# A change to a kernel

A Trainium2 kernel in raw Bass. Each change is traced through the code before it is run; then its result is given, and at the end why.

## The inputs

The reference program's inputs, by name, type and shape:

~~~text
x: float32 [32, 128, 256]
ctx_1024: float32 [32, 128, 256]
g_xattn: float32 [1]
g_ffn: float32 [1]
L0_xattn_Wi: float32 [256, 256]
L0_xattn_bi: float32 [256]
L0_xattn_Wg: float32 [256, 256]
L0_xattn_bg: float32 [256]
L0_xattn_A: float32 [256, 256]
L0_xattn_Bm: float32 [256, 256]
L0_xattn_Wo: float32 [256, 256]
L0_xattn_bo: float32 [256]
L0_xattn_decay: float32 [1, 16, 1]
L0_ffn_W1: float32 [1024, 256]
L0_ffn_b1: float32 [1024]
L0_ffn_W2: float32 [256, 1024]
L0_ffn_b2: float32 [256]
~~~

## The kernel

This version passes the check below. Parts that the changes do not touch are left out, as marked.

~~~python
import concourse.bass as bass
from concourse import mybir
from contextlib import ExitStack
def build(nc, x_in, x_rows_in, ctx_in, wsq_in, w1_in, w2_in, cols_in, rows_in, out):
    f32 = mybir.dt.float32
    f32r = mybir.dt.float32r
    f16 = mybir.dt.float16
    bf16 = mybir.dt.bfloat16
    i32 = mybir.dt.int32
    ALU = mybir.AluOpType
    ACT = mybir.ActivationFunctionType
    AX = mybir.AxisListType
    P = 128
    NC, _, TILES, D = x_in.shape
    K = D // P
    B = ctx_in.shape[3]
    T = ctx_in.shape[4]
    N = B * T
    F = w1_in.shape[2] // P
    PAIRS = F // 2
# ... lines 21 to 28 left out
    assert K == 2 and T * B * K <= 512 and TILES * P == N and F % 2 == 0 and NC % 2 == 0
    C_BI, C_BG, C_DECAY, C_B1 = 0, K, 2 * K, 3 * K
    C_GX, C_GF = 3 * K + F, 3 * K + F + 1
    NCOLS = 3 * K + F + 2
    WI, WG, BM, WA, WO = range(5)
    ctx = ExitStack()
    with ctx:
# ... lines 36 to 39 left out
        wsq = [sb(f"wsq{n}", [P, K, D]) for n in range(5)]
        wi_hi, wi_lo = sb("wi_hi", [P, K, D], f32r), sb("wi_lo", [P, K, D], f32r)
        wg_hi, wg_lo = sb("wg_hi", [P, K, D], f32r), sb("wg_lo", [P, K, D], f32r)
        bm_hi, bm_lo = sb("bm_hi", [P, K, D], f32r), sb("bm_lo", [P, K, D], f32r)
        aw_hi, aw_lo = sb("aw_hi", [P, K, D], f32r), sb("aw_lo", [P, K, D], f32r)
        a_hi, a_lo = sb("a_hi", [P, K, D], f16), sb("a_lo", [P, K, D], f16)
        wo_hi, wo_lo = sb("wo_hi", [P, K, D], f16), sb("wo_lo", [P, K, D], f16)
        w1_raw, w2_raw = sb("w1_raw", [P, K, F * P]), sb("w2_raw", [P, F, D])
        w1_q, w2_q = sb("w1_q", [P, K, F * P], bf16), sb("w2_q", [P, F, D], bf16)
        w_abs, unused = sb("w_abs", [P, 4, F * D // 2]), sb("unused", [P, 1])
        w_round = sb("w_round", [P, 2 * F * D])
        whole_up, whole_down = sb("whole_up", [P, 1]), sb("whole_down", [P, 1])
        cols = sb("cols", [P, NCOLS])
        rows = sb("rows", [P, 2, D])
        bo_g, b2_g = sb("bo_g", [P, D]), sb("b2_g", [P, D])
        b1_s = sb("b1_s", [P, F])
# ... lines 56 to 59 left out
        tops = sb("tops", [P, 3])
# ... lines 61 to 69 left out
        S_A, S_CH, I_CH, S_WO, S_X, S_H = (sc[:, n:n + 1] for n in range(6))
        gates = sb("gates", [P, 2])
        gate_sc = sb("gate_sc", [P, 2])
        gsum = sb("gsum", [P, 4])
# ... lines 74 to 80 left out
        keep = sb("keep", [P, K, B, T + 1])
# ... lines 82 to 90 left out
        inp_hi, inp_lo = sb("inp_hi", [P, K, N], f32r), sb("inp_lo", [P, K, N], f32r)
# ... lines 92 to 105 left out
        h_hi, h_lo = sb("h_hi", [P, F, N], f16), sb("h_lo", [P, F, N], f16)
        y = sb("y", [P, 2, TILES, D])
        end_hi, end_lo = sb("end_hi", [P, F, N], f16), sb("end_lo", [P, F, N], f16)
# ... lines 109 to 111 left out
        ret_ps, inp_ps = bank("ret_ps"), bank("inp_ps")
        hid_ps = [bank("hid_ps0"), bank("hid_ps1")]
        y_ps, att_ps = bank("y_ps"), bank("att_ps")
        cols_in_s, rows_in_s = sem("cols_in_s"), sem("rows_in_s")
        wsq_in_s = [sem(f"wsq_in{n}") for n in range(5)]
# ... lines 117 to 124 left out
        dve_prep = sem("dve_prep")
        act_prep = sem("act_prep")
        pool_prep = sem("pool_prep")
# ... lines 128 to 133 left out
        inp_sum, inp_set, inp_hi_set, inp_lo_set = sem("inp_sum"), sem("inp_set"), sem("inp_hi_set"), sem("inp_lo_set")
        gate_sum, gate_set = sem("gate_sum"), sem("gate_set")
# ... lines 136 to 164 left out
        def split(q):
            return upto(q) - 1
# ... lines 167 to 184 left out
        CHUNK, NEXT_CHUNK, THIRD, FOURTH = (0, 0), (0, 1), (0, 2), (0, 3)
        HIDDEN_SLOTS = (0, 1, 2, 4)
        LAST, NEXT = (0, NC - 1), (0, NC - 2)
        PAR = (NC - 1) % 2
        END_ATT, END_T, END_Y = (ret_ps, att_ps), (inp_ps, pre_ps[1 - PAR]), (inp_ps, ret_ps)
        FIRST_T, FIRST_INP = (ret_ps, att_ps), (inp_ps, hid_ps[0])
        FIRST_GATE, FIRST_PRE = (ret_ps, att_ps), (pre_ps[0], y_ps)
        HALF = T // TILES
        def rows_of(t):
            return slice(t * P, (t + 1) * P)
        def quarter(w, n):
            size = F * D // QUARTERS
            return w[:, :, :].rearrange("p k n -> p (k n)")[:, n * size:(n + 1) * size]
        def round_of(n):
            size = F * D // QUARTERS
            return w_round[:, n * size:(n + 1) * size]
        def step_cols(j):
            return slice(j * B, (j + 1) * B)
        QUARTERS = 4
# ... lines 204 to 210 stand in the diff
        WHOLES = [n for at in WHOLE_AT.values() for n in at]
        adone = {name: n + 1 for n, name in enumerate(APREP)}
        block = ctx.enter_context(nc.Block())
        @block.sync
        def _(sp):
            def load_norm(q):
                if exists(plus(q, -2)):
                    sp.wait_ge(xh1_set, upto(plus(q, -2)))
                    sp.wait_ge(squared, upto(plus(q, -2)))
                sp.dma_start(x_norm[:, q[1] % 2, :, :], x_rows_in[number(q)]).then_inc(x_norm_in[q[1] % 2], 16)
                sp.dma_start(cx[:, q[1] % 2, :, :, :], ctx_in[number(q)]).then_inc(cx_in[q[1] % 2], 16)
            sp.dma_start(x_norm[:, 0, 0, :], x_in[0][:, 0, :]).then_inc(early_x, 16)
            sp.dma_start(cx[:, 0, :, :, :], ctx_in[0]).then_inc(cx_in[0], 16)
            sp.dma_start(x_norm[:, 0, 1, :], x_in[0][:, 1, :]).then_inc(x_norm_in[0], 16)
            for n in (WA, WG, BM):
                sp.dma_start(wsq[n][:, :, :], wsq_in[n]).then_inc(wsq_in_s[n], 16)
# ... lines 227 to 234 left out
            def body(c):
                norm, project, chain, attend, ffn = stages(c)
# ... lines 237 to 254 left out
        def _(pool):
# ... lines 256 to 280 left out
            def whole_low(name, high, part, weight):
                pool.wait_ge(act_prep, adone[name])
                nc.gpsimd.tensor_tensor(part[:, :, :], wsq[weight][:, :, :], high[:, :, :].bitcast(f32),
                                        ALU.subtract).then_inc(pool_prep, 1)
# ... lines 285 to 294 left out
            whole_low("wi", wi_hi, wi_lo, WI)
            whole_low("wg", wg_hi, wg_lo, WG)
            pool.wait_ge(dve_prep, done["inv"])
            nc.gpsimd.tensor_scalar(S_WO, inv[:, 1:2], WEIGHT_TOP, None, ALU.mult)
            nc.gpsimd.tensor_scalar(S_X, inv[:, 2:3], HIDDEN_TOP / HIDDEN_SCALE, None, ALU.mult)
            nc.gpsimd.tensor_scalar(S_H, inv[:, 2:3], HIDDEN_TOP, None, ALU.mult).then_inc(pool_prep, 1)
            def body(c):
                norm, project, chain, attend, ffn = stages(c)
# ... lines 303 to 322 left out
                if chain and peeled != NC - 1:
                    if isinstance(c[0], int) and c[1] == 0:
                        pool.wait_ge(act_prep, adone["bo_b2"])
# ... lines 326 to 339 left out
        def _(act):
            act.dma_start(cols[:, :], cols_in).then_inc(cols_in_s, 16)
            act.dma_start(wsq[WI][:, :, :], wsq_in[WI]).then_inc(wsq_in_s[WI], 16)
            act.dma_start(wsq[WO][:, :, :], wsq_in[WO]).then_inc(wsq_in_s[WO], 16)
            act.wait_ge(const_set, 4)
            nc.scalar.activation(unused[:, :], ones[:, 0:1], ACT.Sigmoid)
            act.wait_ge(cols_in_s, 16)
            nc.scalar.activation(gates[:, :], cols[:, C_GX:C_GX + 2], ACT.Tanh).then_inc(act_prep, 1)
            def carry(q):
                act.wait_ge(r_set, upto(q))
                nc.scalar.copy(cx2[:, :, :, 0], r[:, :, :, T]).then_inc(r_carried, 1)
            def square(q):
                act.wait_ge(cx_in[q[1] % 2], landed(q))
                if exists(plus(q, -1)):
                    act.wait_ge(r_set, upto(plus(q, -1)))
                nc.scalar.activation(cx2[:, :, :, 1:T + 1], cx[:, q[1] % 2, :, :, :], ACT.Square).then_inc(squared, 1)
            act.wait_ge(dve_prep, done["zero"])
            for k in range(K):
                last = nc.scalar.activation(keep[:, k, :, 1:T + 1], keep[:, k, :, 1:T + 1], ACT.Identity,
# ... lines 359 to 364 stand in the diff
                                            accum_out=tops[:, n:n + 1])
            last.then_inc(act_prep, 1)
            def ret_high(q):
                act.wait_ge(ret_set, upto(q))
                nc.scalar.copy(ret_hi[:, :, :], ret[:, :, :]).then_inc(ret_hi_set, 1)
            def inp_out(q):
                act.wait_ge(inp_sum, upto(q))
                for m in range(K):
                    last = nc.scalar.activation(inp[:, m, :].rearrange("p (t b) -> p b t", t=T),
# ... lines 374 to 379 stand in the diff
                act.wait_ge(gate_sum, upto(q))
                for m in range(K):
                    last = nc.scalar.activation(gate[:, q[1] % 2, m, :], ret_ps[:, m * N:(m + 1) * N], ACT.Sigmoid,
                                                bias=cols[:, C_BG + m:C_BG + m + 1])
                last.then_inc(gate_set, 1)
            def first_inp(t):
                act.wait_ge((early_inp_sum, inp_sum)[t], 1)
                for m in range(K):
                    last = nc.scalar.activation(inp_first[:, m, rows_of(t)], FIRST_INP[t][:, m * P:(m + 1) * P], ACT.Identity,
                                                bias=cols[:, C_BI + m:C_BI + m + 1])
                last.then_inc((early_inp, inp_set)[t], 1)
            def first_scaled(t):
                act.wait_ge((early_inp_sum, inp_sum)[t], 1)
                act.wait_ge(dve_prep, done["bi_s"])
                for m in range(K):
                    last = nc.scalar.activation(inp_scaled[:, m, rows_of(t)], FIRST_INP[t][:, m * P:(m + 1) * P],
                                                ACT.Identity, bias=bi_s[:, m:m + 1], scale=S_CH)
                last.then_inc(early_scaled, 1)
            def first_gate(t):
                act.wait_ge((early_gate_sum, gate_sum)[t], 1)
                for m in range(K):
                    last = nc.scalar.activation(gate[:, 0, m, rows_of(t)], FIRST_GATE[t][:, m * P:(m + 1) * P],
                                                ACT.Sigmoid, bias=cols[:, C_BG + m:C_BG + m + 1])
                last.then_inc((early_gate, gate_set)[t], 1)
            def first_tanh(j):
                act.wait_ge(step_sum, j + 1)
                act.wait_ge(dve_prep, done["s_a"])
                sums = FIRST_PRE[j // HALF][:, 0:K * P].rearrange("p (k n) -> p k n", k=K)
                nc.scalar.activation(state[:, 0, :, step_cols(j)], sums[:, :, step_cols(j % HALF)],
                                     ACT.Tanh, scale=I_CH).then_inc(state_set, 1)
            def rest_high(q):
                act.wait_ge(rest_set, upto(q))
                nc.scalar.copy(rest_hi[:, :, :], rest[:, :, :]).then_inc(rest_hi_set, 1)
            def norm_apply(q):
                act.wait_ge(shifted1, upto(q) - (1 if q is NEXT_CHUNK else 2))
                act.wait_ge(xh1_t, upto(plus(q, -1)))
                act.wait_ge(x_norm_in[q[1] % 2], landed(q))
                for t in range(TILES):
                    last = nc.scalar.activation(xh1[:, t, :], x_norm[:, q[1] % 2, t, :], ACT.Identity,
                                                bias=shift1[:, t:t + 1], scale=rs1[:, t:t + 1])
                last.then_inc(xh1_set, 1)
# ... lines 421 to 436 left out
            def hidden_high(q, p):
                act.wait_ge(hid_set, upto(q, PAIRS, p + 1))
                nc.scalar.copy(h_hi[:, 2 * p:2 * p + 2, :], hid[:, p % 2, :, :]).then_inc(h_hi_set, 1)
# ... lines 440 to 444 left out
            def half_sum(n):
                w = (w1_raw[:, :, :].rearrange("p k n -> p (k n)") if n < 2 else
                     w2_raw[:, :, :].rearrange("p f n -> p (f n)"))
                act.wait_ge(w1_in_s[n] if n < 2 else w2_in_s, 16)
                size = F * D // 2
                return nc.scalar.activation(w_abs[:, n, :], w[:, n % 2 * size:(n % 2 + 1) * size], ACT.Abs,
                                            accum_out=gsum[:, n:n + 1])
            def scaled_high(high, weight, by):
                act.wait_ge(wsq_in_s[weight], 16)
                nc.scalar.mul(high[:, :, :], wsq[weight][:, :, :], by).then_inc(act_prep, 1)
            def whole(n):
                w, piece = n // QUARTERS, n % QUARTERS
                act.wait_ge(dve_prep, done["thr"])
                nc.scalar.activation(round_of(n), quarter((w1_raw, w2_raw)[w], piece), ACT.Identity,
                                     bias=whole_up[:, :], scale=per_mean[:, w:w + 1]).then_inc(rounded, 1)
            def ternary(n):
                w, piece = n // QUARTERS, n % QUARTERS
                act.wait_ge(rounded, WHOLES.index(n) + 1)
                nc.scalar.activation(quarter((w1_q, w2_q)[w], piece), round_of(n), ACT.Sign,
# ... lines 464 to 479 stand in the diff
            def end_normed_high(t):
                act.wait_ge(end_t, t + 1)
                nc.scalar.mul(xt_hi[:, PAR, :, rows_of(t)], END_T[t][:, 0:K * P].rearrange("p (k n) -> p k n", k=K),
                              S_X).then_inc(end_xt_hi, 1)
            def end_hidden(t, h):
                act.wait_ge(end_hid_sum, 2 * t + h + 1)
                if t == 0:
                    act.wait_ge(h_lo_set, upto(NEXT, PAIRS, PAIRS - 1 + h))
                else:
                    act.wait_ge(end_h_lo, h + 1)
                whole = hid[:, h, :, :].rearrange("p u n -> p (u n)")
                for u in range(4):
                    last = nc.scalar.activation(whole[:, u * P:(u + 1) * P], hid_ps[h][:, u * P:(u + 1) * P], ACT.Relu,
                                                bias=b1_s[:, 4 * h + u:4 * h + u + 1], scale=HIDDEN_SCALE)
                last.then_inc(end_hid, 1)
                act.wait_ge(end_hid, 2 * t + h + 1)
# ... lines 496 to 520 stand in the diff
                nc.scalar.mul(b2_g[:, :], rows[:, 1, :], gates[:, 1:2])
                nc.scalar.mul(bo_g[:, :], rows[:, 0, :], gates[:, 0:1]).then_inc(act_prep, 1)
                act.wait_ge(pool_prep, pdone["sc"])
                scaled_high(wo_hi, WO, S_WO)
            def prepare(j):
                for n in WHOLE_AT.get((1, j), ()):
                    whole(n)
                for n in SIGN_AT.get((1, j), ()):
                    ternary(n)
            def second():
                state_high(CHUNK)
                tanh_step(NEXT_CHUNK, 0)
                ret_high(THIRD)
                half_sum(1)
                tanh_step(NEXT_CHUNK, 1)
                half_sum(2)
                half_sum(3).then_inc(act_prep, 1)
# ... lines 538 to 543 stand in the diff
                tanh_step(NEXT_CHUNK, 4)
                gate_out(THIRD)
                prepare(4)
                tanh_step(NEXT_CHUNK, 5)
                rest_high(THIRD)
                carry(THIRD)
                square(FOURTH)
                prepare(5)
                tanh_step(NEXT_CHUNK, 6)
                normed_high(CHUNK)
                norm_apply(FOURTH)
                prepare(6)
                tanh_step(NEXT_CHUNK, 7)
                prepare(7)
            def body(c):
                norm, project, chain, attend, ffn = stages(c)
                peeled = c[1] if isinstance(c[0], int) else None
                if attend:
                    state_high(attend)
                for j in range(T):
                    if chain:
                        tanh_step(chain, j)
                    if j == 1 and project:
                        ret_high(project)
                    if j in HIDDEN_SLOTS and ffn:
                        hidden(ffn, HIDDEN_SLOTS.index(j))
                        hidden_high(ffn, HIDDEN_SLOTS.index(j))
                    if j == T // TILES and peeled == NC - 1:
# ... lines 572 to 577 stand in the diff
                        if norm:
                            carry(project)
                            square(norm)
                    if j == 6:
                        if project:
                            rest_high(project)
                        if attend:
                            normed_high(attend)
                        if norm:
                            norm_apply(norm)
                    for n in WHOLE_AT.get((peeled, j), ()):
                        whole(n)
                    for n in SIGN_AT.get((peeled, j), ()):
                        ternary(n)
            run(body, first, second)
            end_state_high(1)
            for p in (0, 1):
# ... lines 595 to 606 left out
        def _(dve):
            def prep(name, ins):
                ins.then_inc(dve_prep, 1)
                dve.wait_ge(dve_prep, done[name])
# ... lines 611 to 620 left out
            def norm_apply(q):
                dve.wait_ge(rstd1, upto(q))
                if exists(plus(q, -1)):
                    dve.wait_ge(xh1_t, upto(plus(q, -1)))
                for t in range(TILES):
                    last = nc.vector.tensor_scalar(xh1[:, t, :], x_norm[:, q[1] % 2, t, :], mv1[:, t, 0:1],
                                                   rs1[:, t:t + 1], ALU.subtract, ALU.mult)
                last.then_inc(xh1_set, 1)
            def scan(q):
                dve.wait_ge(squared, upto(q))
                if exists(plus(q, -1)):
                    dve.wait_ge(r_carried, upto(plus(q, -1)))
                nc.vector.tensor_tensor_scan(r[:, :, :, :].rearrange("p k b t -> p (k b t)"),
                                             keep[:, :, :, :].rearrange("p k b t -> p (k b t)"),
                                             cx2[:, :, :, :].rearrange("p k b t -> p (k b t)"),
                                             0.0, ALU.mult, ALU.add).then_inc(r_set, 1)
            def retain(q):
                dve.wait_ge(xh1_t, upto(q))
                dve.wait_ge(r_set, upto(q))
                nc.vector.tensor_tensor(ret[:, :, :].rearrange("p k (b t) -> p k b t", t=T),
                                        ret_ps[:, :].rearrange("p (k b t) -> p k b t", k=K, t=T),
                                        r[:, :, :, 1:T + 1], ALU.mult).then_inc(ret_set, 1)
            def ret_low(q):
                dve.wait_ge(ret_hi_set, split(q))
                nc.vector.tensor_tensor(ret_lo[:, :, :], ret[:, :, :], ret_hi[:, :, :].bitcast(f32),
                                        ALU.subtract).then_inc(ret_lo_set, 1)
            def inp_low(q):
                dve.wait_ge(inp_hi_set, split(q))
                nc.vector.tensor_tensor(inp_lo[:, :, :], inp[:, :, :], inp_hi[:, :, :].bitcast(f32),
                                        ALU.subtract).then_inc(inp_lo_set, 1)
# ... lines 651 to 655 left out
            def rest_low(q):
                dve.wait_ge(rest_hi_set, split(q))
# ... lines 658 to 761 left out
            def scaled_low(name, high, part, weight, by):
                dve.wait_ge(act_prep, adone[name])
                high = high[:, :, :] if high.dtype == f16 else high[:, :, :].bitcast(f32)
                prep(f"{name}_lo", nc.vector.scalar_tensor_tensor(out=part[:, :, :], in0=wsq[weight][:, :, :],
                                                                  scalar=by, in1=high, op0=ALU.mult,
                                                                  op1=ALU.subtract))
            def scan_half(k):
                return nc.vector.tensor_tensor_scan(r[:, k, :, :].rearrange("p b t -> p (b t)"),
                                                    keep[:, k, :, :].rearrange("p b t -> p (b t)"),
# ... lines 771 to 778 left out
                dve.wait_ge((early_rstd, rstd1)[t], 1)
                nc.vector.tensor_scalar(xh1[:, t, :], x_norm[:, 0, t, :], mv1[:, t, 0:1], rs1[:, t:t + 1],
                                        ALU.subtract, ALU.mult).then_inc((early_xh, xh1_set)[t], 1)
            def first_retain(t):
                dve.wait_ge((early_t, xh1_t)[t], 1)
                dve.wait_ge(r_set, 1)
                now = r[:, :, :, 1 + t * HALF:1 + (t + 1) * HALF].rearrange("p k b t -> p k t b")
                nc.vector.tensor_tensor(ret_first[:, :, rows_of(t)].rearrange("p k (t b) -> p k t b", b=B),
                                        FIRST_T[t][:, 0:K * P].rearrange("p (k t b) -> p k t b", k=K, b=B),
                                        now, ALU.mult).then_inc((early_ret, ret_set)[t], 1)
            def first_rest(t):
                dve.wait_ge((early_gate, gate_set)[t], 1)
                dve.wait_ge(early_scaled, t + 1)
                nc.vector.scalar_tensor_tensor(out=rest_first[:, :, rows_of(t)], in0=gate[:, 0, :, rows_of(t)], scalar=1.0,
                                               in1=inp_scaled[:, :, rows_of(t)], op0=ALU.subtract, op1=ALU.mult,
                                               reverse0=True).then_inc((early_rest, rest_set)[t], 1)
# ... lines 795 to 800 stand in the diff
            first_apply(0)
# ... lines 802 to 810 stand in the diff
            prep("top", nc.vector.tensor_scalar(pow2[:, :].bitcast(i32), top[:, :].bitcast(i32), 0x7F800000, None,
                                                ALU.bitwise_and))
            prep("inv", nc.vector.reciprocal(inv[:, :], pow2[:, :]))
            first_retain(1)
            prep("s_ch", nc.vector.tensor_scalar(S_CH, inv[:, 0:1], WEIGHT_TOP * STATE_SCALE, None, ALU.mult))
            nc.vector.tensor_scalar(bi_s[:, :], cols[:, C_BI:C_BI + K], S_CH, None, ALU.mult).then_inc(dve_prep, 1)
            nc.vector.tensor_scalar(I_CH, pow2[:, 0:1], 1.0 / (WEIGHT_TOP * STATE_SCALE), None, ALU.mult)
            nc.vector.tensor_scalar(S_A, inv[:, 0:1], WEIGHT_TOP, None, ALU.mult).then_inc(dve_prep, 1)
            dve.wait_ge(x_norm_in[1], landed(NEXT_CHUNK))
            nc.vector.bn_stats(st1[:, 0, :], x_norm[:, 1, 0, :])
            nc.vector.bn_stats(st1[:, 1, :], x_norm[:, 1, 1, :]).then_inc(stats1, 1)
# ... lines 822 to 829 stand in the diff
                                        ALU.mult, ALU.mult)
                nc.vector.tensor_scalar(gate_sc[:, 1:2], pow2[:, 2:3], 1.0 / HIDDEN_TOP, gates[:, 1:2], ALU.mult, ALU.mult)
                prep("gates_out", nc.vector.tensor_scalar(b1_s[:, :], cols[:, C_B1:C_B1 + F], S_H, None, ALU.mult))
            def sums_of_partition():
                dve.wait_ge(act_prep, adone["sums"])
                prep("gpart", nc.vector.tensor_reduce(gpart[:, :], gsum[:, :].rearrange("p (w h) -> p w h", w=2),
                                                                  AX.X, ALU.add))
            def threshold():
                dve.wait_ge(pe_prep, 2)
                prep("gmean", nc.vector.tensor_scalar(thr[:, :], hid_ps[1][:, 0:2], 1.0 / (F * P * D), Q_EPS,
                                                      ALU.mult, ALU.add))
# ... lines 841 to 850 stand in the diff
                inp_low(NEXT_CHUNK)
                gated_state(CHUNK, 5)
# ... lines 853 to 861 stand in the diff
                scaled_low("wo", wo_hi, wo_lo, WO, S_WO)
            def second():
                gated_state(NEXT_CHUNK, 0)
                state_low(CHUNK)
                gated_state(NEXT_CHUNK, 1)
                retain(THIRD)
                gated_state(NEXT_CHUNK, 2)
                ret_low(THIRD)
                gated_state(NEXT_CHUNK, 3)
                sums_of_partition()
                threshold()
                gates_of_columns()
                residual(CHUNK)
                gated_state(NEXT_CHUNK, 4)
                inp_low(THIRD)
                x1_stats(CHUNK)
# ... lines 878 to 882 left out
                rest_all(THIRD)
                x1_apply(CHUNK)
                gated_state(NEXT_CHUNK, 7)
                rest_low(THIRD)
                normed_low(CHUNK)
                scan(FOURTH)
            def body(c):
                norm, project, chain, attend, ffn = stages(c)
                peeled = c[1] if isinstance(c[0], int) else None
                for j in range(T):
# ... lines 893 to 901 left out
                    if j == 1:
                        if project:
                            retain(project)
# ... lines 905 to 908 left out
                    if j == 2:
                        if project:
                            ret_low(project)
# ... lines 912 to 922 left out
                    if j == 4:
                        if project:
                            inp_low(project)
# ... lines 926 to 932 left out
                    if j == 6:
                        if project:
                            rest_all(project)
                        if norm:
                            scan(norm)
                    if j == 7:
                        if project:
                            rest_low(project)
# ... lines 941 to 968 left out
        def _(pe):
# ... lines 970 to 979 left out
            def normed_t(q):
                pe.wait_ge(xh1_set, upto(q))
                for t in range(TILES):
                    for k in range(K):
                        last = nc.tensor.transpose(ret_ps[:, k * N + t * P:k * N + (t + 1) * P],
                                                   xh1[:, t, k * P:(k + 1) * P], ident[:, :])
                last.then_inc(xh1_t, 1)
            def high_terms(ps, w_hi, w_lo, v_hi, start=True):
                for m in range(K):
                    cut = slice(m * P, (m + 1) * P)
                    for k in range(K):
                        for w in (w_hi, w_lo):
                            nc.tensor.matmul(ps[:, m * N:(m + 1) * N], w[:, k, cut], v_hi[:, k, :],
                                             start=start and m == 0 and k == 0 and w is w_hi, stop=False,
                                             skip_group_check=True)
            def low_terms(ps, w_hi, v_lo, stop=True):
                for m in range(K):
                    cut = slice(m * P, (m + 1) * P)
                    for k in range(K):
                        last = nc.tensor.matmul(ps[:, m * N:(m + 1) * N], w_hi[:, k, cut], v_lo[:, k, :],
                                                start=False, stop=stop and k == K - 1, skip_group_check=True)
                return last
            def inp_product(q):
                if q is NEXT_CHUNK:
                    pe.wait_ge(pool_prep, pdone["wi_lo"])
                pe.wait_ge(ret_hi_set, split(q))
                high_terms(inp_ps, wi_hi, wi_lo, ret_hi)
                pe.wait_ge(ret_lo_set, split(q))
                low_terms(inp_ps, wi_hi, ret_lo).then_inc(inp_sum, 1)
            def gate_product(q):
                if q is NEXT_CHUNK:
                    pe.wait_ge(pool_prep, pdone["wg_lo"])
                pe.wait_ge(inp_hi_set, split(q))
                high_terms(ret_ps, wg_hi, wg_lo, inp_hi)
                pe.wait_ge(inp_lo_set, split(q))
                low_terms(ret_ps, wg_hi, inp_lo).then_inc(gate_sum, 1)
            def from_inp(q, m):
                if m == 0 and q is NEXT_CHUNK:
                    pe.wait_ge(dve_prep, done["bm_lo"])
                if m == 0 and exists(plus(q, -2)):
                    pe.wait_ge(state_set, upto(plus(q, -2), T))
                parts(lambda m: pre_ps[q[1] % 2][:, m * N:(m + 1) * N], bm_hi, bm_lo, inp_hi, inp_lo,
                      start=True, stop=False, blocks=(m,))
            def from_rest(q):
                if q is NEXT_CHUNK:
                    pe.wait_ge(dve_prep, done["aw_lo"])
                pe.wait_ge(rest_hi_set, split(q))
                high_terms(pre_ps[q[1] % 2], aw_hi, aw_lo, rest_hi, start=False)
                pe.wait_ge(rest_lo_set, split(q))
                return low_terms(pre_ps[q[1] % 2], aw_hi, rest_lo, stop=False)
            def step(q, j):
                pe.wait_ge(m_hi_set, fed(q, j))
                for m in range(K):
                    for k in range(K):
                        for w in (a_hi, a_lo):
# ... lines 1035 to 1038 left out
                for m in range(K):
                    for k in range(K):
                        last = nc.tensor.matmul(pre_ps[q[1] % 2][:, m * N + j * B:m * N + (j + 1) * B],
                                                a_hi[:, k, m * P:(m + 1) * P], m_lo[:, k, :],
# ... lines 1043 to 1076 left out
            def y_product(q, f):
# ... lines 1078 to 1082 left out
                for t in range(TILES):
                    for h in (h_hi, h_lo):
                        last = nc.tensor.matmul(y_ps[:, t * D:(t + 1) * D], h[:, f, t * P:(t + 1) * P], w2_q[:, f, :],
                                                start=f == 0 and t == 0 and h is h_hi,
                                                stop=f == F - 1 and h is h_lo, skip_group_check=True)
                if f == F - 1:
# ... lines 1089 to 1116 left out
            def end_y_product(t, h):
# ... lines 1118 to 1120 left out
                for f in range(4 * h, 4 * h + 4):
                    for part in (end_hi, end_lo):
                        last = nc.tensor.matmul(END_Y[t][:, 0:D], part[:, f, rows_of(t)], w2_q[:, f, :],
                                                start=f == 0 and part is end_hi, stop=f == F - 1 and part is end_lo)
# ... lines 1125 to 1129 left out
            def whole(bank, weight, moving, t, start=True, stop=True):
                for m in range(K):
                    for k in range(K):
                        last = nc.tensor.matmul(bank[:, m * P:(m + 1) * P], wsq[weight][:, k, m * P:(m + 1) * P],
# ... lines 1134 to 1136 left out
            def first_t(t):
                pe.wait_ge((early_xh, xh1_set)[t], 1)
                for k in range(K):
                    last = nc.tensor.transpose(FIRST_T[t][:, k * P:(k + 1) * P], xh1[:, t, k * P:(k + 1) * P], ident[:, :])
                last.then_inc((early_t, xh1_t)[t], 1)
            def first_inp(t):
                pe.wait_ge(wsq_in_s[WI], 16)
                pe.wait_ge((early_ret, ret_set)[t], 1)
                whole(FIRST_INP[t], WI, ret_first, t).then_inc((early_inp_sum, inp_sum)[t], 1)
            def first_gate(t):
                pe.wait_ge(wsq_in_s[WG], 16)
                pe.wait_ge((early_inp, inp_set)[t], 1)
                whole(FIRST_GATE[t], WG, inp_first, t).then_inc((early_gate_sum, gate_sum)[t], 1)
            def first_from_inp(t):
                pe.wait_ge(wsq_in_s[BM], 16)
                pe.wait_ge(early_scaled, t + 1)
                whole(FIRST_PRE[t], BM, inp_scaled, t, stop=False)
            def first_from_rest(t):
                pe.wait_ge(wsq_in_s[WA], 16)
                pe.wait_ge((early_rest, rest_set)[t], 1)
                return whole(FIRST_PRE[t], WA, rest_first, t, start=False, stop=False)
            def first_step(j):
                bank, at = FIRST_PRE[j // HALF], j % HALF * B
                pe.wait_ge(m_hi_set, fed(CHUNK, j))
                for m in range(K):
                    for k in range(K):
                        for w in (a_hi, a_lo):
                            nc.tensor.matmul(bank[:, m * P + at:m * P + at + B], w[:, k, m * P:(m + 1) * P], m_hi[:, k, :],
                                             start=False, stop=False, skip_group_check=True)
                pe.wait_ge(m_lo_set, fed(CHUNK, j))
                for m in range(K):
                    for k in range(K):
                        last = nc.tensor.matmul(bank[:, m * P + at:m * P + at + B], a_hi[:, k, m * P:(m + 1) * P],
                                                m_lo[:, k, :], start=False, stop=k == K - 1, skip_group_check=True)
                last.then_inc(step_sum, 1)
            pe.wait_ge(idle_set, 1)
# ... lines 1173 to 1190 stand in the diff
                first_step(2)
                pe.wait_ge(pool_prep, pdone["wi_lo"])
                pe.wait_ge(ret_hi_set, split(NEXT_CHUNK))
                high_terms(inp_ps, wi_hi, wi_lo, ret_hi)
                pe.wait_ge(ret_lo_set, split(NEXT_CHUNK))
                low_terms(inp_ps, wi_hi, ret_lo).then_inc(inp_sum, 1)
# ... lines 1197 to 1206 stand in the diff
            def second():
                step(NEXT_CHUNK, 0)
                normed_t(THIRD)
                pe.wait_ge(dve_prep, done["wo_lo"])
                step(NEXT_CHUNK, 1)
                output_product(CHUNK, 0)
                output_product(CHUNK, 1)
                step(NEXT_CHUNK, 2)
                inp_product(THIRD)
                pe.wait_ge(dve_prep, done["gpart"])
                nc.tensor.matmul(hid_ps[1][:, 0:2], ones[:, :], gpart[:, :], start=True, stop=True).then_inc(pe_prep, 1)
                step(NEXT_CHUNK, 3)
                step(NEXT_CHUNK, 4)
                gate_product(THIRD)
                step(NEXT_CHUNK, 5)
                from_inp(THIRD, 0)
                from_inp(THIRD, 1)
# ... lines 1224 to 1226 left out
                from_rest(THIRD)
            def body(c):
                norm, project, chain, attend, ffn = stages(c)
                peeled = c[1] if isinstance(c[0], int) else None
                for j in range(T):
                    if chain:
                        step(chain, j)
                    if ffn and j < PAIRS:
                        if peeled == 2 and j in (0, 2):
                            pe.wait_ge(act_prep, adone[f"ternary{(2, 3)[j // 2]}"])
                        hidden_product(ffn, j)
                    if j == 0 and project:
                        normed_t(project)
                    if j < TILES and attend:
                        output_product(attend, j)
                    if j == 2 and project:
                        inp_product(project)
                    if j == 4 and ffn:
                        if peeled == 2:
                            pe.wait_ge(act_prep, adone[f"ternary{QUARTERS + 1}"])
                        y_product(ffn, 2)
                        y_product(ffn, 3)
                    if j == 4 and project:
                        gate_product(project)
                    if ffn:
                        for f in {3: (0, 1), 5: (4, 5), 6: (6, 7)}.get(j, ()):
                            if peeled == 2 and f % 2 == 0:
                                pe.wait_ge(act_prep, adone[f"ternary{QUARTERS + f // 2}"])
# ... lines 1255 to 1259 left out
                    if project:
                        if j == 6:
                            from_inp(project, 0)
                            from_inp(project, 1)
                        if j == 7:
                            from_rest(project)
# ... lines 1266 to 1279 left out
            for f in range(4, F):
# ... lines 1281 to 1287 left out
def kernel(x, ctx_1024, g_xattn, g_ffn, L0_xattn_Wi, L0_xattn_bi, L0_xattn_Wg, L0_xattn_bg, L0_xattn_A,
# ... lines 1289 to 1292 left out
    P, T = 128, 8
    x, ctx = np.asarray(x), np.asarray(ctx_1024)
    B, S, D = x.shape
# ... lines 1296 to 1303 left out
    gates = np.broadcast_to(np.concatenate([np.asarray(g_xattn), np.asarray(g_ffn)])[None, :], (P, 2))
    arrays = {
# ... lines 1306 to 1311 left out
        "cols_in": np.concatenate([column(L0_xattn_bi), column(L0_xattn_bg), column(decay), column(L0_ffn_b1), gates],
# ... lines 1313 to 1322 left out
~~~

## The check

Each version is built for the chip and then run in the instruction-level simulator with its race detector on. The run must end, and the outputs must be finite and agree with the reference within bounds. A version can fail by a data race, a semaphore race, a deadlock, NaN or inf, wrong values, a read of memory that it has not written, or a refusal by the build. The simulator fills memory that was never written with NaN and refuses most reads of bytes that still belong to an earlier tile. The race detector takes semaphore waits and drains, with what follows from them, as order. Queue order serves between TensorE's matmuls and transposes, except in the row-tile case below; on another engine it does not order a compute instruction's write after an earlier compute instruction's read, whatever the distance. It also counts as data races, when nothing orders them, two engines on one PSUM bank and 32-partition quadrant, reads included; two matmuls from different row tiles of one tiling mode into one bank and quadrant; and two Pool instructions in which different Q7 cores both read or both write the same 16 partitions, the cores being counted from each operand's start partition. A wait on an engine's compute instruction covers its earlier compute instructions. Most reads of SBUF or PSUM bytes last written under another tensor's name are refused, padding included.

## Change 1, to the kernel above

~~~diff
--- before.py
+++ after.py
@@ -204,7 +204,7 @@
         PREP = ["zero", "b1_top", "bound", "top", "inv", "s_ch", "bi_s", "s_a", "a_lo", "bm_lo", "aw_lo",
                 "wo_lo", "gpart", "gmean", "thr", "gates_out"]
         done = {name: n + 1 for n, name in enumerate(PREP)}
-        APREP = ["gates", "keep", "tops", "wi", "wg", "a", "bm", "aw", "bo_b2", "wo", "sums"]
+        APREP = ["gates", "keep", "wi", "tops", "wg", "a", "bm", "aw", "bo_b2", "wo", "sums"]
         PPREP = ["wi_lo", "wg_lo", "sc"]
         pdone = {name: n + 1 for n, name in enumerate(PPREP)}
         APREP += [f"ternary{n}" for at in SIGN_AT.values() for n in at]
@@ -359,6 +359,8 @@
                                             bias=cols[:, C_DECAY + k:C_DECAY + k + 1])
             last.then_inc(act_prep, 1)
             square((0, 0))
+            act.wait_ge(wsq_in_s[WI], 16)
+            nc.scalar.copy(wi_hi[:, :, :], wsq[WI][:, :, :]).then_inc(act_prep, 1)
             for n, weight in enumerate((WA, WO)):
                 act.wait_ge(wsq_in_s[weight], 16)
                 last = nc.scalar.activation(w_abs[:, n, 0:K * D], wsq[weight][:, :, :].rearrange("p k n -> p (k n)"), ACT.Abs,
@@ -374,6 +376,7 @@
                                                 inp_ps[:, m * N:(m + 1) * N].rearrange("p (b t) -> p b t", t=T), ACT.Identity,
                                                 bias=cols[:, C_BI + m:C_BI + m + 1])
                 last.then_inc(inp_set, 1)
+            def inp_high(q):
                 act.wait_ge(inp_set, upto(q))
                 nc.scalar.copy(inp_hi[:, :, :], inp[:, :, :]).then_inc(inp_hi_set, 1)
             def gate_out(q):
@@ -464,16 +467,15 @@
                                      bias=whole_down[:, :]).then_inc(act_prep, 1)
             carry(CHUNK)
             square(NEXT_CHUNK)
+            act.wait_ge(wsq_in_s[WG], 16)
+            nc.scalar.copy(wg_hi[:, :, :], wsq[WG][:, :, :]).then_inc(act_prep, 1)
             first_inp(0)
             first_scaled(0)
-            first_inp(1)
-            act.wait_ge(wsq_in_s[WI], 16)
-            nc.scalar.copy(wi_hi[:, :, :], wsq[WI][:, :, :]).then_inc(act_prep, 1)
-            first_gate(0)
-            act.wait_ge(wsq_in_s[WG], 16)
-            nc.scalar.copy(wg_hi[:, :, :], wsq[WG][:, :, :]).then_inc(act_prep, 1)
             act.wait_ge(dve_prep, done["s_a"])
             scaled_high(a_hi, WA, S_A)
+            first_gate(0)
+            norm_apply(NEXT_CHUNK)
+            first_inp(1)
             def end_state_high(t):
                 act.wait_ge(state_set, upto(LAST, T, (t + 1) * (T // TILES)))
                 nc.scalar.mul(s_hi[:, :, rows_of(t)], state[:, PAR, :, rows_of(t)], OUT_SCALE).then_inc(end_s_hi, 1)
@@ -496,25 +498,25 @@
                 nc.scalar.copy(end_hi[:, 4 * h:4 * h + 4, rows_of(t)],
                                whole.rearrange("p (u n) -> p u n", u=4)).then_inc(end_h_hi, 1)
             def first():
-                norm_apply(NEXT_CHUNK)
                 first_tanh(0)
                 first_scaled(1)
+                ret_high(NEXT_CHUNK)
+                first_tanh(1)
                 first_gate(1)
-                first_tanh(1)
-                ret_high(NEXT_CHUNK)
                 first_tanh(2)
                 scaled_high(bm_hi, BM, S_CH)
+                inp_out(NEXT_CHUNK)
                 first_tanh(3)
-                inp_out(NEXT_CHUNK)
+                inp_high(NEXT_CHUNK)
+                scaled_high(aw_hi, WA, S_CH)
                 first_tanh(4)
-                scaled_high(aw_hi, WA, S_CH)
                 carry(NEXT_CHUNK)
                 square(THIRD)
+                half_sum(0)
                 first_tanh(5)
                 gate_out(NEXT_CHUNK)
                 first_tanh(6)
                 rest_high(NEXT_CHUNK)
-                half_sum(0)
                 first_tanh(7)
                 act.wait_ge(act_prep, adone["gates"])
                 act.wait_ge(rows_in_s, 16)
@@ -538,6 +540,7 @@
                 prepare(1)
                 tanh_step(NEXT_CHUNK, 2)
                 inp_out(THIRD)
+                inp_high(THIRD)
                 prepare(2)
                 tanh_step(NEXT_CHUNK, 3)
                 prepare(3)
@@ -572,6 +575,7 @@
                         end_state_high(0)
                     if j == 3 and project:
                         inp_out(project)
+                        inp_high(project)
                     if j == 5:
                         if project:
                             gate_out(project)
@@ -795,6 +799,9 @@
             nc.vector.memset(keep[:, :, :, :], 0.0).then_inc(dve_prep, 1)
             first_stats(0)
             first_stats(1)
+            dve.wait_ge(cols_in_s, 16)
+            nc.vector.tensor_reduce(tops[:, 2:3], cols[:, C_B1:C_B1 + F], AX.X, ALU.max,
+                                    apply_absolute_value=True).then_inc(dve_prep, 1)
             dve.wait_ge(squared, 1)
             dve.wait_ge(act_prep, adone["keep"])
             scan_half(0)
@@ -802,9 +809,6 @@
             scan_half(1).then_inc(r_set, 1)
             first_retain(0)
             first_apply(1)
-            dve.wait_ge(cols_in_s, 16)
-            nc.vector.tensor_reduce(tops[:, 2:3], cols[:, C_B1:C_B1 + F], AX.X, ALU.max,
-                                    apply_absolute_value=True).then_inc(dve_prep, 1)
             dve.wait_ge(pe_prep, 1)
             nc.vector.tensor_scalar(top[:, 0:2], y_ps[:, 0:2], 2.0 ** -60, None, ALU.max)
             prep("bound", nc.vector.tensor_scalar(top[:, 2:3], y_ps[:, 2:3], HIDDEN_BOUND, None, ALU.add))
@@ -822,8 +826,9 @@
             dve.wait_ge(stats1, upto(NEXT_CHUNK))
             norm_mean(NEXT_CHUNK)
             scan(NEXT_CHUNK)
+            scaled_low("a", a_hi, a_lo, WA, S_A)
             first_rest(0)
-            scaled_low("a", a_hi, a_lo, WA, S_A)
+            retain(NEXT_CHUNK)
             def gates_of_columns():
                 dve.wait_ge(act_prep, adone["gates"])
                 nc.vector.tensor_scalar(gate_sc[:, 0:1], pow2[:, 1:2], 1.0 / (WEIGHT_TOP * OUT_SCALE), gates[:, 0:1],
@@ -841,10 +846,9 @@
                 prep("thr", nc.vector.reciprocal(per_mean[:, :], thr[:, :]))
             def first():
                 gated_state(CHUNK, 1)
-                retain(NEXT_CHUNK)
+                ret_low(NEXT_CHUNK)
                 gated_state(CHUNK, 2)
                 first_rest(1)
-                ret_low(NEXT_CHUNK)
                 gated_state(CHUNK, 3)
                 scaled_low("bm", bm_hi, bm_lo, BM, S_CH)
                 gated_state(CHUNK, 4)
@@ -853,9 +857,9 @@
                 scaled_low("aw", aw_hi, aw_lo, WA, S_CH)
                 gated_state(CHUNK, 6)
                 rest_all(NEXT_CHUNK)
-                scan(THIRD)
                 gated_state(CHUNK, 7)
                 rest_low(NEXT_CHUNK)
+                scan(THIRD)
                 norm_stats(THIRD)
                 norm_mean(THIRD)
                 norm_apply(THIRD)
@@ -1173,18 +1177,18 @@
             keep_warm(30)
             pe.wait_ge(const_set, 5)
             first_t(0)
-            first_t(1)
-            first_inp(0)
             pe.wait_ge(act_prep, adone["tops"])
             pe.wait_ge(dve_prep, done["b1_top"])
             nc.tensor.matmul(y_ps[:, 0:3], ones[:, :], tops[:, :], start=True, stop=True).then_inc(pe_prep, 1)
-            first_inp(1)
+            first_inp(0)
+            first_t(1)
             first_gate(0)
             first_from_inp(0)
-            first_gate(1)
+            first_inp(1)
+            normed_t(NEXT_CHUNK)
             first_from_rest(0).then_inc(step_sum, 1)
             def first():
-                normed_t(NEXT_CHUNK)
+                first_gate(1)
                 pe.wait_ge(dve_prep, done["a_lo"])
                 first_step(1)
                 first_from_inp(1)
@@ -1197,10 +1201,14 @@
                 first_step(3)
                 first_from_rest(1)
                 first_step(4)
+                pe.wait_ge(pool_prep, pdone["wg_lo"])
+                pe.wait_ge(inp_hi_set, split(NEXT_CHUNK))
+                high_terms(ret_ps, wg_hi, wg_lo, inp_hi)
                 first_step(5)
-                gate_product(NEXT_CHUNK)
+                pe.wait_ge(inp_lo_set, split(NEXT_CHUNK))
+                low_terms(ret_ps, wg_hi, inp_lo).then_inc(gate_sum, 1)
+                from_inp(NEXT_CHUNK, 0)
                 first_step(6)
-                from_inp(NEXT_CHUNK, 0)
                 from_inp(NEXT_CHUNK, 1)
                 first_step(7)
                 from_rest(NEXT_CHUNK)
~~~

### Trace

1. Hunks in order.
- APREP: "wi" becomes 3 and "tops" 4.
- ACT start: the wi_hi copy goes before the two Abs sums.
- inp_out loses its second half, now inp_high (inp, inp_hi, inp_hi_set).
- ACT prologue: wg_hi, a_hi, first_gate(0), norm_apply(NEXT_CHUNK) and first_inp(1) are reordered.
- ACT first(): ret_high, first_gate(1), inp_out, inp_high, aw and half_sum(0) move.
- ACT second() and body call inp_high after inp_out.
- DVE: b1_top goes before the scans, and "a" low before first_rest(0). retain(NEXT_CHUNK) leaves first(), ret_low comes earlier, scan(THIRD) later.
- PE: the tops matmul, first_t(1), first_inp(1), normed_t(NEXT_CHUNK) and first_gate(1) move. The NEXT gate product is split around first_step(5), and from_inp(NEXT_CHUNK, 0) precedes step 6.

2. Do the act_prep counts match? ACT increments in this order: gates 1, keep 2, wi_hi 3, Abs sums 4, wg_hi 5, a_hi 6, bm_hi 7, aw_hi 8, bo_b2 9, wo_hi 10. The new list gives the same numbers. Pool's whole_low waits 3 and 5, and PE waits 4 for tops. All are increments of one engine in order, so each wait covers its own producer.

3. dve_prep: memset(keep) gives 1, tensor_reduce of tops[:, 2:3] gives 2, bound 3. PREP agrees. The second increment may now come before ACT reads "zero", but `>= 1` is met by the memset, which is earlier on the same engine. The reduce reads cols after `dve.wait_ge(cols_in_s, 16)`. PE waits both adone["tops"] and done["b1_top"] before reading tops.

4. Can the prologue deadlock? PE: first_t(0), tops matmul, first_inp(0), which needs early_ret from first_retain(0) and nothing later. Then first_t(1) needs xh1_set 1 from first_apply(1), which DVE issues before its pe_prep wait. DVE then passes pe_prep 1, makes top and inv, and runs first_retain(1) on xh1_t 1, then s_ch, bi_s, s_a. ACT does wg_hi, first_inp(0), first_scaled(0) on bi_s, and a_hi on s_a. DVE scaled_low("a") waits act_prep 6, issued before ACT's first_gate(0). DVE's scan(NEXT_CHUNK) ahead of it needs squared 2 and r_carried 1, both issued by ACT before wg_hi. No cycle.

5. Next links: PE first_gate(0) needs early_inp; first_from_inp(0) needs early_scaled 1; first_inp(1) needs ret_set 1. normed_t(NEXT_CHUNK) needs xh1_set 2 from ACT norm_apply(NEXT_CHUNK), which needs shifted1 1 and xh1_t 1. The producer of shifted1 stands in left-out lines. In the older order that apply preceded the first tanh, so the producer cannot need state; the visible Pool waits (act_prep 3, 5 and inv) are all met by then. Then first_from_rest(0) needs early_rest, which DVE issues before retain(NEXT_CHUNK). retain waits xh1_t 2, already issued by PE ahead of that. It closes.

6. ret_ps, the riskiest bank. Writers and readers: first_t(0), read by first_retain(0); first_gate(0), read by ACT; normed_t(NEXT_CHUNK), read by retain; the gate product of NEXT. Does normed_t overtake ACT's sigmoid read? ACT issues first_gate(0) before norm_apply, and `pe.wait_ge(xh1_set, upto(q))` with value 2 can only be met by that apply; a wait on it covers ACT's earlier read. Can first_gate(0) overtake retain(0)? early_inp follows early_inp_sum, which follows early_ret. The gate product waits inp_hi_set 1, after inp_set 2, inp_sum 2, ret_hi_set 1 and ret_set 2, so the DVE read is complete.

7. Other banks. att_ps: first_t(1), read by first_retain(1), then first_gate(1), which waits inp_set 1, itself behind ret_set 1. hid_ps[0]: written by first_inp(1), read by ACT only. inp_ps: ACT's first_scaled(0) read precedes ret_high(NEXT_CHUNK), and PE's high_terms waits ret_hi_set 1. y_ps: DVE's reads of the bounds end before inv, hence before bi_s; first_from_inp(1) waits early_scaled 2, whose activation waits bi_s. No two engines meet in one bank.

8. xh1 and r in SBUF. norm_apply(NEXT_CHUNK) overwrites xh1 after xh1_t 1, which covers both first transposes. scan(NEXT_CHUNK) overwrites r after first_retain(1) read it; queue order does not serve, but prep("s_ch") increments after that read and waits on it. ACT's own read is covered by r_carried 1. scan(THIRD) overwrites r read by retain(NEXT_CHUNK): ret_low waits ret_hi_set 1, whose ACT copy waited ret_set 2. Ordered, and the scan now stands after more waits.

9. retain reads r written by scan(NEXT_CHUNK) and waits r_set 2. first_rest(0) no longer has the a_lo wait behind it. Its gate[:, 0] bytes are next overwritten by gate_out(THIRD), which depends on rest products and later PE work that waited early_rest. Closed.

10. first() by steps. Step 0: tanh 0 on step_sum 1, then first_scaled(1), then ret_high with ret_set 2 already queued. DVE gated 1, ret_low. PE first_gate(1), first_step(1), first_from_inp(1). ACT tanh 1, first_gate(1). DVE gated 2, first_rest(1) on gate_set 1. PE step 2, then inp product NEXT with ret_lo_set 1: inp_sum 2. ACT tanh 2, bm_hi, inp_out. DVE gated 3, bm_lo. PE step 3, first_from_rest(1) on rest_set 1, step 4. ACT tanh 3, inp_high on inp_set 2, aw_hi, tanh 4. All move forward.

11. Steps 4 to 7: DVE gated 4, inp_low, gated 5, aw_lo. PE high_terms on wg_lo and inp_hi_set 1, first_step(5) in y_ps, then low_terms in ret_ps: different banks, so start does not clear the open group. from_inp(NEXT_CHUNK, 0) uses pre_ps[1], after bm_lo, inp_hi and inp_lo have all been waited for. ACT tanh 5, gate_out on gate_sum 2, tanh 6, rest_high. DVE gated 6, rest_all, gated 7, rest_low. PE step 6, step 7, from_rest. No cycle.

12. half_sum(0) now runs after square(THIRD) and waits w1_in_s[0]. The w1 transfer is in left-out lines; the visible load_norm waits need only xh1_set and squared values already reached. Its w_abs and gsum writes stay on ACT. "sums" is still incremented after half_sum(3).

13. Is inp_high complete everywhere? inp_out is called with NEXT_CHUNK, THIRD and project, each now followed by inp_high before DVE's inp_low needs it. inp_high waits `inp_set`. In between, nothing writes inp: the only gap holds first_tanh(3). The f32r copies are the same instructions as before, so operands stay legal.

14. Weighing: counts, banks and WAR pairs all close. The riskiest new access is normed_t(NEXT_CHUNK) into ret_ps straight after ACT's first_gate(0) read, closed by xh1_set 2 coming from an ACT instruction queued after that read. What remains is the unseen Pool and SP lines. The forecast is a pass.

Verdict before the run: it passes the check (chance of passing: 85 in 100).

### Result

The version passed the check.

## Why change 1 passed

A near version read memory that it had not written, or went out of bounds:

~~~text
RuntimeError: Attempt to read data for sbuf tensor gsum (id: 54) accessed memory that's partially uninitialized
~~~

From that version to this one:

~~~diff
--- before.py
+++ after.py
@@ -513,4 +513,5 @@
                 carry(NEXT_CHUNK)
                 square(THIRD)
+                half_sum(0)
                 first_tanh(5)
                 gate_out(NEXT_CHUNK)
~~~

The move of `half_sum(0)` is where the change could most easily break. In `first()` it goes from after `rest_high(NEXT_CHUNK)` to after `square(THIRD)`. That call alone writes `gsum[:, 0:1]`, through `accum_out=gsum[:, n:n + 1]`; `half_sum(1)`, `(2)` and `(3)` in `second()` fill the other three columns. `sums_of_partition()` reads all four through `gsum[:, :]`.

The near version has the old call removed and the new one not put in. Its message, a read of "partially uninitialized" `gsum`, fits one missing column of four. The reader is likely that `tensor_reduce`, since the message names no instruction.

No count exposes the loss. `half_sum(0)` increments nothing; only `half_sum(3).then_inc(act_prep, 1)` makes `adone["sums"]`. The wait is therefore met with or without column 0.

In this version the call stands ahead of `half_sum(3)` on ACT, and a wait on an engine's compute instruction covers its earlier compute instructions, by the check's rule. So `dve.wait_ge(act_prep, adone["sums"])` covers all four writes. The deciding rule comes from the check and the message: every byte that a `tensor_reduce` reads must have been written first.

The new traffic in `ret_ps` is ordered too: `normed_t(NEXT_CHUNK)` waits for `xh1_set` 2, made on ACT after the read in `first_gate(0)`.

On a chip. No chip run of this version is shown, and a pass in the simulator leaves that open.

The trace in hindsight. The forecast was right. Step 12 met the moved call and named its writes to `w_abs` and `gsum` and the later "sums" increment, but did not name the reader of all four columns. Steps 4, 6, 7, 8 and 11 close the reordered banks and waits. Step 9 is thin: `early_rest` covers `first_rest(0)`, while `first_rest(1)` is covered by `rest_set`, which step 10 lists. Step 5 inferred the unseen producer of `shifted1`, and step 12 left the w1 transfer open; the pass settles both for the simulator.

To carry over. When a call that fills one column of a shared accumulator is moved, check that it stands exactly once before the increment its reader waits for, especially where the call itself increments no semaphore.
